# A change to a kernel

A Trainium2 kernel in Tile for eight cores. Each change is traced through the code before it is run; then its result is given, and at the end why.

## The inputs

From the reference program:

~~~python
kernel_name = 'mk_seq_preln_d1_jaxref_r8_197ccc'
~~~

The reference program's inputs, by name, type and shape, before any split over the cores:

~~~text
L0_attn_x: bfloat16 [4, 1024, 128]
L0_attn_Wq: bfloat16 [128, 512]
L0_attn_Wkv: bfloat16 [128, 1024]
L0_attn_Wout: bfloat16 [512, 128]
L0_attn_lambda_q1: bfloat16 [32]
L0_attn_lambda_k1: bfloat16 [32]
L0_attn_lambda_q2: bfloat16 [32]
L0_attn_lambda_k2: bfloat16 [32]
L0_attn_gamma: bfloat16 [64]
L0_ffn_sim_matrix: bfloat16 [128, 16]
L0_ffn_gates: bfloat16 [16]
L0_ffn_q_proj: bfloat16 [16, 128, 64]
L0_ffn_k_proj: bfloat16 [16, 128, 64]
L0_ffn_v_proj: bfloat16 [16, 128, 64]
L0_ffn_o_proj: bfloat16 [16, 64, 128]
~~~

## The kernel

This version passes the check below.

~~~python
import math
from collections import deque
from contextlib import ExitStack
import numpy as np
import concourse.bass as bass
import concourse.tile as tile
from concourse import mybir
from concourse.libnrt import (
    PhysicalAddress,
    get_dma_mask_from_physical,
    logical_to_physical_core_id,
)
F32 = mybir.dt.float32
BF = mybir.dt.bfloat16
AF = mybir.ActivationFunctionType
OP = mybir.AluOpType
LAMBDA_INIT = 0.8 - 0.6 * math.exp(-0.3 * 1)
NPASS = 4
NEG = -1e30
BIG = 1e30
def input_shard_spec():
    return {}
def _phys(arm, rank):
    first = arm.logical - arm.logical % 8
    return logical_to_physical_core_id(first + rank, arm.node_id_4, trn_type="TRN2")
def kernel(tc, ins, outs):
    nc = tc.nc
    out = outs[0]
    x = ins["L0_attn_x"]
    with ExitStack() as es:
        const = es.enter_context(tc.sbuf_pool(name="const", bufs=1))
        work = es.enter_context(tc.sbuf_pool(name="work", bufs=2))
        fwork = es.enter_context(tc.sbuf_pool(name="fwork", bufs=3))
        ppool = es.enter_context(tc.sbuf_pool(name="ppool", bufs=4))
        psS = es.enter_context(tc.psum_pool(name="psS", bufs=3))
        psA = es.enter_context(tc.psum_pool(name="psA", bufs=1))
        psM = es.enter_context(tc.psum_pool(name="psM", bufs=1))
        def sbank(shape, dt, name):
            return psS.tile(shape, dt, name=name, tag="S")
        def mbank(shape, dt, name):
            return psM.tile(shape, dt, name=name, tag="m")
        pid = nc.sync.partition_id()
        bidx = pid // 2
        par = pid % 2
        x5 = x.rearrange("b (i p two) c -> b two p i c", i=4, two=2, p=128)
        xq = const.tile([128, 4, 128], BF, name="xq")
        xo = const.tile([128, 4, 128], BF, name="xo")
        src = x5[bass.ds(bidx, 1), bass.ds(par, 1)].rearrange("b t p i c -> (b t p) i c")
        nc.sync.dma_start(out=xq[:], in_=src)
        src = x5[bass.ds(bidx, 1), bass.ds(1 - par, 1)].rearrange("b t p i c -> (b t p) i c")
        nc.sync.dma_start(out=xo[:], in_=src)
        wq = const.tile([128, 512], BF, name="wq")
        wkv = const.tile([128, 1024], BF, name="wkv")
        nc.scalar.dma_start(out=wq[:], in_=ins["L0_attn_Wq"][:, :])
        nc.scalar.dma_start(out=wkv[:], in_=ins["L0_attn_Wkv"][:, :])
        ptab = nc.inline_tensor(
            np.stack([np.full((128,), NEG, np.float32), np.zeros((128,), np.float32)]),
            name="ptab",
        )
        pb32 = const.tile([128, 128], F32, name="pb32")
        nc.sync.dma_start(
            out=pb32[:], in_=ptab[bass.ds(par, 1), :].rearrange("a c -> (a c)").partition_broadcast(128)
        )
        lamv = const.tile([128, 4, 32], BF, name="lamv")
        for i, n in enumerate(["q1", "k1", "q2", "k2"]):
            nc.sync.dma_start(
                out=lamv[:, i, :], in_=ins["L0_attn_lambda_" + n][:].partition_broadcast(128)
            )
        gcol = const.tile([128, 1], BF, name="gcol")
        for i in range(2):
            nc.sync.dma_start(
                out=gcol[64 * i : 64 * i + 64, :], in_=ins["L0_attn_gamma"][:].unsqueeze(1)
            )
        wout = const.tile([128, 4, 128], BF, name="wout")
        nc.sync.dma_start(
            out=wout[:], in_=ins["L0_attn_Wout"].rearrange("(a p) c -> p a c", p=128)
        )
        simt = const.tile([128, 16], BF, name="simt")
        nc.sync.dma_start(out=simt[:], in_=ins["L0_ffn_sim_matrix"][:, :])
        gat = const.tile([128, 16], BF, name="gat")
        nc.sync.dma_start(out=gat[:], in_=ins["L0_ffn_gates"][:].partition_broadcast(128))
        wqk2 = const.tile([128, 16, 2, 64], BF, name="wqk2")
        wv2 = const.tile([128, 16, 64], BF, name="wv2")
        wo2 = const.tile([128, 8, 128], BF, name="wo2")
        nc.sync.dma_start(out=wqk2[:, :, 0, :], in_=ins["L0_ffn_q_proj"].rearrange("e c d -> c e d"))
        nc.sync.dma_start(out=wqk2[:, :, 1, :], in_=ins["L0_ffn_k_proj"].rearrange("e c d -> c e d"))
        nc.sync.dma_start(out=wv2[:], in_=ins["L0_ffn_v_proj"].rearrange("e c d -> c e d"))
        nc.sync.dma_start(
            out=wo2[:],
            in_=ins["L0_ffn_o_proj"].rearrange("e d c -> (e d) c").rearrange("(j p) c -> p j c", p=128),
        )
        ident = const.tile([128, 128], BF, name="ident")
        epsc = const.tile([128, 2], F32, name="epsc")
        def act_pow(out, in_, expo, bias=0.0, scale=1.0):
            nc.scalar.activation(out, in_, AF.Ln, bias=bias, scale=scale)
            nc.scalar.activation(out, out, AF.Exp, scale=expo)
        ones = const.tile([128, 128], BF, name="ones")
        hmask = const.tile([128, 2], F32, name="hmask")
        V = const.tile([128, 8, 8, 65], BF, name="V")
        gath = [const.tile([128, 8, 128], BF, name=f"gath{p}") for p in range(NPASS)]
        kv = [const.tile([128, 256], BF, name=f"kv{p}") for p in range(NPASS)]
        kvr = [const.tile([128, 256], BF, name=f"kvr{p}") for p in range(NPASS)]
        trib = const.tile([128, 128], BF, name="trib")
        sel = const.tile([16, 16, 128], BF, name="sel")
        sel2 = const.tile([16, 8, 2, 64], BF, name="sel2")
        def early_consts():
            nc.vector.memset(ident[:], 0.0)
            nc.vector.memset(ones[:], 1.0)
            for g in range(4):
                nc.vector.memset(hmask[32 * g : 32 * g + 32, g % 2 : g % 2 + 1], 1.0)
                nc.vector.memset(hmask[32 * g : 32 * g + 32, 1 - g % 2 : 2 - g % 2], 0.0)
            nc.gpsimd.affine_select(
                out=ident[:], in_=ident[:], compare_op=OP.not_equal, fill=1.0, base=0,
                pattern=[[-1, 128]], channel_multiplier=1,
            )
            nc.scalar.preload_act_table_set("natural_log_exp_and_others")
            nc.vector.memset(epsc[:, 0:1], 1e-5)
            nc.vector.memset(epsc[:, 1:2], 1e-30)
            nc.gpsimd.memset(V[:, :, :, 64:65], 1.0)
        def late_consts():
            nc.gpsimd.memset(trib[:], 0.0)
            nc.gpsimd.affine_select(
                out=trib[:], in_=trib[:], compare_op=OP.is_ge, fill=NEG, base=0,
                pattern=[[1, 128]], channel_multiplier=-1,
            )
            nc.gpsimd.memset(sel[:], 0.0)
            nc.gpsimd.affine_select(
                out=sel[:], in_=sel[:], compare_op=OP.not_equal, fill=1.0, base=0,
                pattern=[[-1, 16], [0, 128]], channel_multiplier=1,
            )
            nc.gpsimd.memset(sel2[:], 0.0)
            nc.gpsimd.affine_select(
                out=sel2[:], in_=sel2[:], compare_op=OP.not_equal, fill=1.0, base=0,
                pattern=[[-2, 8], [-1, 2], [0, 64]], channel_multiplier=1,
            )
            for p in range(NPASS):
                nc.gpsimd.memset(kv[p][64:128, 128:256], 0.0)
        rwd = [nc.dram_tensor(f"rwd{p}", [16, 128], BF) for p in range(NPASS - 1)]
        hT = const.tile([128, 8, 128], BF, name="hT")
        tp8 = psA.tile([128, 8, 128], BF, name="tp8", tag="acc")
        def ln_stats(xt, st, mv, rstd, i0):
            for i in range(i0, i0 + 2):
                nc.vector.bn_stats(out=st[:, i, :], in_=xt[:, i, :])
            for i in range(i0, i0 + 2):
                nc.vector.bn_aggr(out=mv[:, i, :], in_=st[:, i, :])
            act_pow(rstd[:, i0 : i0 + 2], mv[:, i0 : i0 + 2, 1], -0.5, bias=epsc[:, 0:1])
        def ln_tiles(half):
            return [
                const.tile([128, 4, 6], F32, name=f"st{half}"),
                const.tile([128, 4, 2], F32, name=f"mv{half}"),
                const.tile([128, 4], F32, name=f"rstd{half}"),
            ]
        def ln_apply(xt, half, mv, rstd, h, i):
            nc.vector.tensor_scalar(
                h[:, i, :], xt[:, i, :], mv[:, i, 0:1], rstd[:, i : i + 1],
                op0=OP.subtract, op1=OP.mult,
            )
            nc.tensor.transpose(tp8[:, 4 * half + i, :], h[:, i, :], ident[:])
        def ht_evac(b0, n, eng):
            eng(hT[:, b0 : b0 + n, :], tp8[:, b0 : b0 + n, :])
        QT = [const.tile([128, 2, 4, 128], BF, name=f"QT{p}") for p in range(NPASS)]
        KT = [const.tile([128, 8, 128], BF, name=f"KT{c}") for c in range(4)]
        def proj_q(ps, p, c0):
            for c in range(c0, c0 + 2):
                nc.tensor.matmul(
                    ps[:, c - c0, :], wq[:, c * 128 : c * 128 + 128], hT[:, p, :],
                    start=True, stop=True, skip_group_check=True,
                )
        def proj_kx(ps, c, b0, n):
            nc.tensor.matmul(
                ps, wkv[:, c * 128 : c * 128 + 128],
                hT[:, b0 : b0 + n, :].rearrange("c b t -> c (b t)"), start=True, stop=True,
                skip_group_check=True,
            )
        def evac_kx(ps, c, b0, n):
            nc.vector.tensor_copy(KT[c][:, b0 : b0 + n, :].rearrange("p a t -> p (a t)"), ps)
        def proj_vx(ps, c, b0, n):
            for kk in range(n):
                nc.tensor.matmul(
                    ps[:, kk * 128 : kk * 128 + 128], hT[:, b0 + kk, :],
                    wkv[:, 512 + c * 128 : 512 + c * 128 + 128],
                    start=True, stop=True, skip_group_check=True,
                )
        def evac_vx(ps, c, b0, n):
            nc.vector.tensor_copy(
                V[:, b0 : b0 + n, 2 * c : 2 * c + 2, 0:64],
                ps.rearrange("p (k h d) -> p k h d", k=n, h=2),
            )
        accS = [const.tile([128, 8, 2, 65], F32, name=f"accS{i}") for i in range(2)]
        Ss = {}
        Ps = {}
        accs = [None]
        def qk(n, j):
            p, c = UNITS[n // 2]
            g = n % 2
            S = sbank([128, 2, 512], F32, "S")
            Ss[n, j] = S
            for kk in range(4):
                for b in range(2):
                    rows = slice(64 * b, 64 * b + 64)
                    nc.tensor.matmul(
                        S[:, b, kk * 128 : kk * 128 + 128], KT[c][rows, 4 * g + kk, :],
                        QT[p][rows, j, c, :], start=True, stop=True, skip_group_check=True,
                    )
        def ex(n, j):
            P = ppool.tile([128, 2, 4, 128], BF, name="P")
            Ps[n, j] = P
            S = Ss.pop((n, j))
            nc.scalar.activation(
                P[:].rearrange("p b m q -> p b (m q)"), S[:], AF.Exp, scale=32.0 ** -0.5
            )
        def pvmm(n, j):
            p, c = UNITS[n // 2]
            g = n % 2
            P = Ps.pop((n, j))
            if g == 0 and j == 0:
                t = psA.tile([128, 512], F32, name="acc", tag="acc")
                accs[0] = t[:, 0:260].rearrange("p (b j d) -> p b j d", b=2, j=2)
            for b in range(2):
                for kk in range(4):
                    nc.tensor.matmul(
                        accs[0][:, b, j, :], P[:, b, kk, :], V[:, 4 * g + kk, 2 * c + b, :],
                        start=(g == 0 and j == 0 and b == 0 and kk == 0),
                        stop=(g == 1 and kk == 3), skip_group_check=True,
                    )
        early_consts()
        for p in range(NPASS):
            nc.vector.memset(gath[p][:], 0.0)
        groups = [list(range(8))]
        cc = es.enter_context(
            tc.collective(
                replica_groups=groups,
                shared_outs=[t[:] for t in gath] + [t[:] for t in kvr],
                sems=2 * NPASS,
            )
        )
        def arms():
            return tc.SwitchCoreId([mybir.EngineType.Pool], n=256)
        def send(dst_ap, src_ap, arm, rank, sem):
            ph = _phys(arm, rank)
            pa = PhysicalAddress.from_phys(ph)
            mask = get_dma_mask_from_physical(arm.pa.phys, ph)
            cc.remote_dma(
                dst_ap, src_ap, remote_sem=sem, pid=pa.pnc, routing_id=arm.pa.rid,
                dma_engine_mask=mask,
            )
        def n_engines(arm, src_rank, dst_rank):
            return bin(get_dma_mask_from_physical(_phys(arm, src_rank), _phys(arm, dst_rank))).count("1")
        nlam = const.tile([128, 1], F32, name="nlam")
        woutg = const.tile([128, 4, 128], BF, name="woutg")
        simn = const.tile([128, 16], BF, name="simn")
        sig = const.tile([128, 16], F32, name="sig")
        parb = const.tile([128, 128], BF, name="parb")
        def derived():
            lprod = const.tile([128, 2, 32], F32, name="lprod")
            nc.vector.tensor_tensor(lprod[:, 0, :], lamv[:, 0, :], lamv[:, 1, :], OP.mult)
            nc.vector.tensor_tensor(lprod[:, 1, :], lamv[:, 2, :], lamv[:, 3, :], OP.mult)
            lsum = const.tile([128, 2], F32, name="lsum")
            nc.vector.tensor_reduce(lsum[:], lprod[:], mybir.AxisListType.X, OP.add)
            lexp = const.tile([128, 2], F32, name="lexp")
            yield -2
            nc.scalar.activation(lexp[:], lsum[:], AF.Exp)
            yield -3
            nc.vector.tensor_tensor(nlam[:], lexp[:, 1:2], lexp[:, 0:1], OP.subtract)
            nc.vector.tensor_scalar(nlam[:], nlam[:], -LAMBDA_INIT, None, op0=OP.add)
            gsc = const.tile([128, 1], F32, name="gsc")
            nc.vector.tensor_scalar(gsc[:], gcol[:], 1.0 - LAMBDA_INIT, None, op0=OP.mult)
            nc.vector.tensor_scalar(woutg[:], wout[:], gsc[:], None, op0=OP.mult)
            sgx = const.tile([128, 16], F32, name="sgx")
            nc.vector.tensor_scalar(sgx[:], gat[:], -1.0, 80.0, op0=OP.mult, op1=OP.min)
            yield -2
            nc.scalar.activation(sgx[:], sgx[:], AF.Exp)
            sqf = const.tile([128, 16], F32, name="sqf")
            nc.vector.tensor_tensor(sqf[:], simt[:], simt[:], OP.mult)
            sq = const.tile([128, 16], BF, name="sq")
            nc.vector.tensor_copy(sq[:], sqf[:])
            yield 2
            cps = mbank([128, 16], F32, "cps")
            nc.tensor.matmul(cps[:], ones[:], sq[:], start=True, stop=True)
            cn = const.tile([128, 16], F32, name="cn")
            nc.vector.tensor_scalar(cn[:], cps[:], 1e-24, None, op0=OP.max)
            nc.vector.tensor_scalar(sgx[:], sgx[:], 1.0, None, op0=OP.add)
            nc.vector.reciprocal(sig[:], sgx[:])
            yield -2
            act_pow(cn[:], cn[:], -0.5)
            yield -3
            nc.vector.tensor_tensor(simn[:], simt[:], cn[:], OP.mult)
            pd = const.tile([128, 128], F32, name="pd")
            nc.vector.tensor_tensor(pd[:], ident[:], pb32[:], OP.mult)
            nc.vector.tensor_tensor(parb[:], trib[:], pd[:], OP.add)
            yield 1
        def projq_gen(p):
            ps = mbank([128, 4, 128], F32, "pq")
            proj_q(ps[:, 0:2, :], p, 0)
            proj_q(ps[:, 2:4, :], p, 2)
            for j in range(2):
                nc.vector.tensor_scalar(
                    QT[p][:, j, :, :], ps[:], hmask[:, j : j + 1], None, op0=OP.mult
                )
            yield 2
        attn_n = [const.tile([128, 8, 64], BF, name=f"attn_n{i}") for i in range(2)]
        def norm(p, h0, G, tail):
            A = accS[p % 2]
            eng = nc.vector if tail else nc.gpsimd
            O1 = A[:, h0 : h0 + G, 0, 0:64]
            O2 = A[:, h0 : h0 + G, 1, 0:64]
            r = work.tile([128, G, 2], F32, name=f"r{G}")
            nc.vector.reciprocal(r[:], A[:, h0 : h0 + G, :, 64])
            nc.vector.tensor_scalar(r[:, :, 1], r[:, :, 1], nlam[:], None, op0=OP.mult)
            att = work.tile([128, G, 64], F32, name=f"att{G}")
            t2 = work.tile([128, G, 64], F32, name=f"t2{G}")
            eng.tensor_tensor(att[:], O1, r[:, :, 0:1].to_broadcast([128, G, 64]), OP.mult)
            eng.tensor_tensor(t2[:], O2, r[:, :, 1:2].to_broadcast([128, G, 64]), OP.mult)
            eng.tensor_tensor(att[:], att[:], t2[:], OP.add)
            eng.tensor_tensor(t2[:], att[:], att[:], OP.mult)
            yield -5
            ms = work.tile([128, G], F32, name=f"ms{G}")
            nc.vector.tensor_reduce(ms[:], t2[:], mybir.AxisListType.X, OP.add)
            yield -2
            act_pow(ms[:], ms[:], 0.5, bias=epsc[:, 1:2], scale=1.0 / 64.0)
            yield -2
            nc.vector.tensor_scalar(ms[:], ms[:], 1e-8, None, op0=OP.add)
            nc.vector.reciprocal(ms[:], ms[:])
            nc.vector.tensor_tensor(
                attn_n[p % 2][:, h0 : h0 + G, :], att[:],
                ms[:].unsqueeze(2).to_broadcast([128, G, 64]), OP.mult,
            )
            yield 1
        x1s = {}
        done, sent, stored, kvdone = [], [], [], []
        ov = out.rearrange("b (i p two) c -> i p b (two c)", i=4, two=2, p=128)
        def recv(arm, q):
            cc.wait_inc(
                cc.sems[NPASS + q], sum(n_engines(arm, r, 0) for r in range(1, 8)),
                acquire=[gath[q][:]],
            )
        def store(q):
            nc.sync.dma_start(
                out=ov[q], in_=gath[q][:].rearrange("p (b two) c -> p b (two c)", two=2)
            )
        def ffn(p, tail):
            def bank(shape, dt, name):
                return sbank(shape, dt, name) if tail else mbank(shape, dt, name)
            an = attn_n[p % 2][:].rearrange("p h d -> p (h d)")
            x1 = fwork.tile([128, 128], F32, name="x1")
            tp = bank([128, 4, 128], BF, "atp")
            for ch in range(4):
                nc.tensor.transpose(tp[:, ch, :], an[:, ch * 128 : ch * 128 + 128], ident[:])
            aT = fwork.tile([128, 4, 128], BF, name="aT")
            nc.vector.tensor_copy(aT[:], tp[:])
            yield 1
            op = bank([128, 128], F32, "op")
            for ch in range(4):
                nc.tensor.matmul(op[:], aT[:, ch, :], woutg[:, ch, :], start=(ch == 0), stop=(ch == 3))
            nc.vector.tensor_tensor(x1[:], op[:], xq[:, p, :], OP.add)
            st = fwork.tile([128, 6], F32, name="st2")
            nc.vector.bn_stats(out=st[:], in_=x1[:])
            mv = fwork.tile([128, 2], F32, name="mv2")
            nc.vector.bn_aggr(out=mv[:], in_=st[:])
            rs = fwork.tile([128, 2], F32, name="rs")
            if tail:
                act_pow(rs[:, 0:1], mv[:, 1:2], -0.5, bias=epsc[:, 0:1])
                rsq = fwork.tile([128, 1], F32, name="rsq")
                nc.vector.tensor_tensor(rsq[:], rs[:, 0:1], rs[:, 0:1], OP.mult)
                nc.vector.scalar_tensor_tensor(
                    rs[:, 1:2], mv[:, 1:2], 128.0, rsq[:], op0=OP.mult, op1=OP.mult
                )
                nc.vector.tensor_scalar(rs[:, 1:2], rs[:, 1:2], 1e-24, None, op0=OP.max)
                act_pow(rs[:, 1:2], rs[:, 1:2], -0.5)
            else:
                rcp = fwork.tile([128, 1], F32, name="rcp")
                nc.vector.tensor_scalar(rs[:, 0:1], mv[:, 1:2], 1e-5, None, op0=OP.add)
                nc.vector.reciprocal(rcp[:], rs[:, 0:1])
                nc.vector.scalar_tensor_tensor(
                    rs[:, 1:2], mv[:, 1:2], 128.0, rcp[:], op0=OP.mult, op1=OP.mult
                )
                nc.vector.tensor_scalar(rs[:, 1:2], rs[:, 1:2], 1e-24, None, op0=OP.max)
                yield -2
                act_pow(rs[:], rs[:], -0.5)
                yield -2
            h2 = fwork.tile([128, 128], BF, name="h2")
            nc.vector.tensor_scalar(
                h2[:], x1[:], mv[:, 0:1], rs[:, 0:1], op0=OP.subtract, op1=OP.mult
            )
            yield 1
            tp = bank([128, 128], BF, "h2t")
            nc.tensor.transpose(tp[:], h2[:], ident[:])
            h2T = fwork.tile([128, 128], BF, name="h2T")
            nc.vector.tensor_copy(h2T[:], tp[:])
            yield 1
            lg = bank([128, 16], F32, "lg")
            nc.tensor.matmul(lg[:], h2T[:], simn[:], start=True, stop=True)
            L = fwork.tile([128, 24], F32, name="L")
            nc.vector.memset(L[:, 16:24], NEG)
            nc.vector.scalar_tensor_tensor(
                L[:, 0:16], lg[:], rs[:, 1:2], sig[:], op0=OP.mult, op1=OP.subtract
            )
            mx = fwork.tile([128, 8], F32, name="mx")
            nc.vector.max(out=mx[:], in_=L[:, 0:16])
            ia = fwork.tile([128, 2], F32, name="ia")
            nc.vector.tensor_scalar(ia[:, 0:1], mx[:, 0:1], 0.0, None, op0=OP.is_le)
            nc.vector.tensor_scalar(ia[:, 1:2], mx[:, 0:1], 0.0, None, op0=OP.max)
            w = fwork.tile([128, 16], F32, name="w")
            nc.vector.tensor_scalar(
                w[:], L[:, 0:16], 0.0, ia[:, 1:2], op0=OP.max, op1=OP.subtract
            )
            tk = fwork.tile([128, 8], F32, name="tk")
            nc.vector.memset(tk[:, 2:8], NEG)
            nc.vector.tensor_copy(tk[:, 0:2], mx[:, 0:2])
            rp = fwork.tile([128, 24], F32, name="rp")
            nc.vector.match_replace(
                out=rp[:], in_to_replace=tk[:], in_values=L[:], imm_value=BIG
            )
            mk = fwork.tile([128, 16], F32, name="mk")
            nc.vector.tensor_scalar(
                mk[:], rp[:, 0:16], BIG, ia[:, 0:1], op0=OP.is_equal, op1=OP.mult
            )
            nc.vector.scalar_tensor_tensor(
                mk[:], L[:, 0:16], 0.0, mk[:], op0=OP.is_gt, op1=OP.max
            )
            yield -2
            nc.scalar.activation(w[:], w[:], AF.Exp)
            yield -2
            ws = fwork.tile([128, 1], F32, name="ws")
            nc.vector.scalar_tensor_tensor(
                w[:], w[:], 1.0, mk[:], op0=OP.mult, op1=OP.mult, accum_out=ws[:]
            )
            nc.vector.reciprocal(ws[:], ws[:])
            rw = fwork.tile([128, 16], BF, name="rw")
            nc.vector.tensor_scalar(rw[:], w[:], ws[:], None, op0=OP.mult)
            yield 1
            tr = bank([16, 128], BF, "tr")
            nc.tensor.transpose(tr[:], rw[:], ident[:])
            rwT = fwork.tile([16, 128], BF, name="rwT")
            nc.vector.tensor_copy(rwT[:], tr[:])
            yield 1
            hsT = fwork.tile([128, 16, 128], BF, name="hsT")
            rwb2 = fwork.tile([128, 8, 128], BF, name="rwb2")
            if tail:
                for e0 in range(0, 16, 4):
                    ps = bank([128, 4, 128], F32, "rwb")
                    for e in range(4):
                        nc.tensor.matmul(ps[:, e, :], sel[:, e0 + e, :], rwT[:], start=True, stop=True)
                    nc.vector.tensor_tensor(
                        hsT[:, e0 : e0 + 4, :], ps[:],
                        h2T[:].unsqueeze(1).to_broadcast([128, 4, 128]), OP.mult,
                    )
                for e0 in range(0, 8, 4):
                    ps = bank([128, 4, 128], F32, "rwb")
                    for e in range(4):
                        nc.tensor.matmul(
                            ps[:, e, :], sel2[:, e0 + e, :, :].rearrange("p a d -> p (a d)"), rwT[:],
                            start=True, stop=True,
                        )
                    nc.scalar.copy(rwb2[:, e0 : e0 + 4, :], ps[:])
            else:
                nc.sync.dma_start(out=rwd[p][:, :], in_=rwT[:])
                rwb = fwork.tile([128, 16, 128], BF, name="rwbS")
                nc.sync.dma_start(
                    out=rwb[:].rearrange("p e t -> p (e t)"),
                    in_=rwd[p][:, :].rearrange("e t -> (e t)").partition_broadcast(128),
                )
                rv = rwd[p][:, :].rearrange("(j two) t -> two j t", two=2)
                for k in range(2):
                    nc.sync.dma_start(
                        out=rwb2[64 * k : 64 * k + 64, :, :], in_=rv[k].partition_broadcast(64)
                    )
                yield -7
                for e0 in range(0, 16, 8):
                    nc.vector.tensor_tensor(
                        hsT[:, e0 : e0 + 8, :], rwb[:, e0 : e0 + 8, :],
                        h2T[:].unsqueeze(1).to_broadcast([128, 8, 128]), OP.mult,
                    )
                    yield (-1 if e0 == 0 else 1)
            kq = bank([128, 192], F32, "kq")
            for e in range(16):
                nc.tensor.matmul(
                    kq[:, 0:128], wqk2[:, e, :, :].rearrange("p a d -> p (a d)"), hsT[:, e, :],
                    start=(e == 0), stop=(e == 15), skip_group_check=True,
                )
            if not tail:
                yield 1
            for e in range(16):
                nc.tensor.matmul(
                    kq[:, 128:192], hsT[:, e, :], wv2[:, e, :],
                    start=(e == 0), stop=(e == 15), skip_group_check=True,
                )
            q2T = fwork.tile([128, 128], BF, name="q2T")
            nc.vector.tensor_copy(kv[p][0:64, 128:256], kq[64:128, 0:128])
            nc.vector.tensor_copy(
                kv[p][:, 0:128].rearrange("p (a d) -> p a d", a=2),
                kq[:, 128:192].unsqueeze(1).to_broadcast([128, 2, 64]),
            )
            nc.vector.tensor_copy(q2T[:], kq[:, 0:128])
            unsent = [q for q in done if q not in sent]
            for arm in arms():
                me = arm.logical % 8
                send(kvr[p][:], kv[p][:], arm, me ^ 1, cc.sems[p])
                if me != 0:
                    for q in unsent:
                        send(gath[q][:, me, :], gath[q][:, 0, :], arm, 0, cc.sems[NPASS + q])
                elif tail:
                    for q in sent:
                        recv(arm, q)
            if tail:
                for q in sent:
                    store(q)
                stored.extend(sent)
            sent.extend(unsent)
            yield -3
            cc.wait_inc(cc.sems[p], 16, acquire=[kvr[p][:]])
            kvdone.append(p)
            while any(q not in kvdone for q in range(p)):
                yield 1
            blocks = [(kv, p)] + [(s_, j) for j in range(p) for s_ in (kv, kvr)] + [(kvr, p)]
            nb_ = len(blocks)
            P2 = fwork.tile([128, 8, 128], BF, name="P2")
            S2t = {}
            CH = 4
            chunks = [blocks[i : i + CH] for i in range(0, nb_ - 1, CH)]
            if len(chunks[-1]) and chunks[-1][-1] == (kvr, p):
                chunks[-1] = chunks[-1][:-1]
            chunks.append([(kvr, p)])
            bi = 0
            for ch in chunks:
                if not ch:
                    continue
                S2 = bank([128, CH * 128], F32, "S2")
                for k, (s_, j) in enumerate(ch):
                    diag = j == p
                    nc.tensor.matmul(
                        S2[:, k * 128 : k * 128 + 128], s_[j][:, 128:256], q2T[:],
                        start=True, stop=True, skip_group_check=True,
                    )
                    if diag:
                        nc.tensor.matmul(
                            S2[:, k * 128 : k * 128 + 128], ident[:],
                            (trib if s_ is kv else parb)[:], start=False, stop=True,
                            skip_group_check=True,
                        )
                nc.scalar.activation(
                    P2[:, bi : bi + len(ch), :].rearrange("p a q -> p (a q)"),
                    S2[:, 0 : len(ch) * 128], AF.Exp, scale=0.125,
                )
                bi += len(ch)
                yield 1
            pv = bank([128, 130], F32, "pv")
            for bi, (s_, j) in enumerate(blocks):
                nc.tensor.matmul(
                    pv[:, 0:128], s_[j][:, 0:128], P2[:, bi, :],
                    start=(bi == 0), stop=(bi == nb_ - 1), skip_group_check=True,
                )
                nc.tensor.matmul(
                    pv[:, 128:129], P2[:, bi, :], ones[:, 0:1],
                    start=False, stop=(bi == nb_ - 1), skip_group_check=True,
                )
            rl = fwork.tile([128, 1], F32, name="rl")
            pvb = fwork.tile([128, 128], BF, name="pvb")
            nc.vector.tensor_copy(pvb[:], pv[:, 0:128])
            nc.vector.reciprocal(rl[:], pv[:, 128:129])
            mxT = fwork.tile([128, 8, 128], BF, name="mxT")
            for e0 in range(0, 8, 4):
                nc.vector.tensor_tensor(
                    mxT[:, e0 : e0 + 4, :], rwb2[:, e0 : e0 + 4, :],
                    pvb[:].unsqueeze(1).to_broadcast([128, 4, 128]), OP.mult,
                )
            yield 1
            o2 = bank([128, 128], F32, "o2")
            for j in range(8):
                nc.tensor.matmul(
                    o2[:], mxT[:, j, :], wo2[:, j, :], start=(j == 0), stop=(j == 7)
                )
            ob = gath[p][:, 0, :]
            nc.vector.scalar_tensor_tensor(ob, o2[:], rl[:], x1[:], op0=OP.mult, op1=OP.add)
            done.append(p)
            while tail and len(done) < NPASS:
                yield 1
            if tail:
                for arm in arms():
                    me = arm.logical % 8
                    for q in range(NPASS):
                        if me != 0 and q not in sent:
                            send(gath[q][:, me, :], gath[q][:, 0, :], arm, 0, cc.sems[NPASS + q])
                    for q in range(NPASS):
                        if me == 0 and q not in stored:
                            recv(arm, q)
                for q in range(NPASS):
                    if q not in stored:
                        store(q)
            yield 1
        bg = []
        def hook():
            used = False
            for g in list(bg):
                g[0] -= 1
                if g[0] <= 0 and not (used and g[2]):
                    try:
                        used = used or g[2]
                        lag = next(g[1])
                        g[0] = abs(lag)
                        g[2] = lag > 0
                    except StopIteration:
                        bg.remove(g)
        def add(g, psum=True, front=False):
            e = [0, g, psum]
            bg.insert(0, e) if front else bg.append(e)
            return e
        def kv_gens():
            yield from projq_gen(1)
            for c in range(1, 4):
                for g in range(2):
                    ps = mbank([128, 512], F32, "pk")
                    proj_kx(ps[:], c, 4 * g, 4)
                    evac_kx(ps[:], c, 4 * g, 4)
                    yield 1
                    ps = mbank([128, 512], F32, "pvv")
                    proj_vx(ps[:], c, 4 * g, 4)
                    evac_vx(ps[:], c, 4 * g, 4)
                    yield 1
        UNITS = [(0, 0), (1, 0), (0, 1), (1, 1), (0, 2), (0, 3), (1, 2), (1, 3)]
        UNITS += [(2, c) for c in range(4)] + [(3, c) for c in range(4)]
        E = mybir.EngineType
        LASTT = {1: (0, 4), 2: (4, 2), 3: (6, 2)}
        LAST = {1: (0, 4), 3: (4, 4)}
        with tc.manual_schedule(engines={E.PE, E.Activation, E.DVE, E.Pool}):
            st0, mv0, rstd0 = ln_tiles(0)
            st1, mv1, rstd1 = ln_tiles(1)
            h0 = const.tile([128, 4, 128], BF, name="h0")
            h1 = const.tile([128, 4, 128], BF, name="h1")
            ln_stats(xq, st0, mv0, rstd0, 0)
            ln_stats(xq, st0, mv0, rstd0, 2)
            ln_apply(xq, 0, mv0, rstd0, h0, 0)
            ln_apply(xq, 0, mv0, rstd0, h0, 1)
            ht_evac(0, 2, nc.scalar.copy)
            ln_stats(xo, st1, mv1, rstd1, 0)
            ln_apply(xq, 0, mv0, rstd0, h0, 2)
            ln_apply(xq, 0, mv0, rstd0, h0, 3)
            ht_evac(2, 2, nc.scalar.copy)
            qps = sbank([128, 2, 512], F32, "qps")
            kps = sbank([128, 2, 512], F32, "kps")
            proj_q(qps[:, 0, 0:256].rearrange("p (c t) -> p c t", c=2), 0, 0)
            proj_q(qps[:, 0, 256:512].rearrange("p (c t) -> p c t", c=2), 0, 2)
            proj_kx(kps[:, 0, 0:256], 0, 0, 2)
            proj_kx(kps[:, 0, 256:512], 0, 2, 2)
            proj_vx(qps[:, 1, :], 0, 0, 4)
            def qevac(j, c0, n):
                nc.scalar.activation(
                    QT[0][:, j, c0 : c0 + n, :].rearrange("p c t -> p (c t)"),
                    qps[:, 0, c0 * 128 : (c0 + n) * 128], AF.Identity, scale=hmask[:, j : j + 1],
                )
            qevac(0, 0, 1)
            qevac(1, 0, 1)
            evac_kx(kps[:, 0, :], 0, 0, 4)
            qk(0, 0)
            ln_stats(xo, st1, mv1, rstd1, 2)
            qevac(0, 1, 3)
            qevac(1, 1, 3)
            ln_apply(xo, 1, mv1, rstd1, h1, 0)
            ln_apply(xo, 1, mv1, rstd1, h1, 1)
            ht_evac(4, 2, nc.vector.tensor_copy)
            ln_apply(xo, 1, mv1, rstd1, h1, 2)
            ln_apply(xo, 1, mv1, rstd1, h1, 3)
            ht_evac(6, 2, nc.vector.tensor_copy)
            ex(0, 0)
            proj_kx(kps[:, 1, 0:256], 0, 4, 2)
            proj_kx(kps[:, 1, 256:512], 0, 6, 2)
            evac_kx(kps[:, 1, :], 0, 4, 4)
            qk(0, 1)
            evac_vx(qps[:, 1, :], 0, 0, 4)
            vps = mbank([128, 512], F32, "vps")[:]
            proj_vx(vps, 0, 4, 4)
            evac_vx(vps, 0, 4, 4)
            late_consts()
            add(kv_gens())
            add(derived(), False)
            NR = 8 * NPASS
            norms = {p: [] for p in range(NPASS)}
            def chain(p, c, others):
                yield from norm(p, *LAST[c], False)
                while any(o in bg for o in others):
                    yield -1
                yield from ffn(p, False)
            def evac_acc(n):
                p, c = UNITS[n // 2]
                if n % 2 == 0:
                    return
                nc.vector.tensor_copy(accS[p % 2][:, 2 * c : 2 * c + 2, :, :], accs[0])
                if p == NPASS - 1:
                    if c in LASTT:
                        for _ in norm(p, *LASTT[c], True):
                            pass
                elif c == 3:
                    add(chain(p, c, norms[p]), False)
                elif c in LAST:
                    norms[p].append(add(norm(p, *LAST[c], False), False, True))
            for n in range(NR):
                p, c = UNITS[n // 2]
                g = n % 2
                if n > 0:
                    ex(n, 0)
                ex(n, 1)
                if n + 1 < NR:
                    qk(n + 1, 0)
                    qk(n + 1, 1)
                if c == 0 and g == 0 and p in (2 - 1, 2):
                    add(projq_gen(p + 1), True, True)
                if g == 1:
                    hook()
                    pvmm(n - 1, 1)
                    pvmm(n, 0)
                    hook()
                else:
                    if n > 0:
                        pvmm(n - 1, 1)
                        evac_acc(n - 1)
                    hook()
                    pvmm(n, 0)
                    hook()
            pvmm(NR - 1, 1)
            evac_acc(NR - 1)
        bg.append([0, ffn(NPASS - 1, True), True])
        while bg:
            for g in list(bg) + bg[:-1]:
                try:
                    next(g[1])
                except StopIteration:
                    if g in bg:
                        bg.remove(g)
~~~

## The check

Each version is built for the chip and then run in the instruction-level simulator with its race detector on. The run must end, and the outputs must be finite and agree with the reference within bounds. A version can fail by a data race, a semaphore race, a deadlock, NaN or inf, wrong values, a read of memory that it has not written, or a refusal by the build. The simulator fills memory that was never written with NaN and refuses most reads of bytes that still belong to an earlier tile. Tile gives a tile its slot at its first write; tiles of one tag take their slots in the order in which the code first writes them, while other ready work may be reordered; a deadlock over slots is found when the kernel is built. The race detector takes semaphore waits and drains, with what follows from them, as order. Queue order serves between TensorE's matmuls and transposes, except in the row-tile case below; on another engine it does not order a compute instruction's write after an earlier compute instruction's read, whatever the distance. It also counts as data races, when nothing orders them, two engines on one PSUM bank and 32-partition quadrant, reads included; two matmuls from different row tiles of one tiling mode into one bank and quadrant; and two Pool instructions in which different Q7 cores both read or both write the same 16 partitions, the cores being counted from each operand's start partition. A wait on an engine's compute instruction covers its earlier compute instructions. Most reads of SBUF or PSUM bytes last written under another tensor's name are refused, padding included.

## Change 1, to the kernel above

~~~diff
--- before.py
+++ after.py
@@ -33,12 +33,11 @@
         fwork = es.enter_context(tc.sbuf_pool(name="fwork", bufs=3))
         ppool = es.enter_context(tc.sbuf_pool(name="ppool", bufs=4))
         psS = es.enter_context(tc.psum_pool(name="psS", bufs=3))
-        psA = es.enter_context(tc.psum_pool(name="psA", bufs=1))
-        psM = es.enter_context(tc.psum_pool(name="psM", bufs=1))
+        psA = es.enter_context(tc.psum_pool(name="psA", bufs=2))
         def sbank(shape, dt, name):
             return psS.tile(shape, dt, name=name, tag="S")
         def mbank(shape, dt, name):
-            return psM.tile(shape, dt, name=name, tag="m")
+            return psA.tile(shape, dt, name=name, tag="acc")
         pid = nc.sync.partition_id()
         bidx = pid // 2
         par = pid % 2
@@ -708,14 +707,12 @@
                     hook()
                     pvmm(n - 1, 1)
                     pvmm(n, 0)
-                    hook()
                 else:
                     if n > 0:
                         pvmm(n - 1, 1)
                         evac_acc(n - 1)
-                    hook()
                     pvmm(n, 0)
-                    hook()
+                hook()
             pvmm(NR - 1, 1)
             evac_acc(NR - 1)
         bg.append([0, ffn(NPASS - 1, True), True])
~~~

### Trace

1. The hunks in order.
 - Pools: `psM` goes, `psA` becomes `bufs=2`, and `mbank` now takes tag `"acc"` from `psA`. The accumulator, `tp8` and every `mbank` tile share two slots. PSUM total: `psS` 3 x 2 banks plus 2 banks, as before.
 - Main loop: for odd n, one `hook()` runs before the two `pvmm` calls and one after, as before. For even n, the `hook()` between `evac_acc(n - 1)` and `pvmm(n, 0)` is gone and one is left at the end. Two iterations now make 3 hooks, formerly 4.

2. Space and bank size. `tp8` is 8 x 128 x 2 = 2048 bytes, `pq`, `pk` and `pvv` are 512 fp32 = 2048 bytes, and `acc` is 2048 bytes. Each fits one bank. The sum of 8 banks is exactly the PSUM the Trainium skill states (PSUM page), and it is unchanged.

3. Can the shared tag block itself? `tp8` and `vps` come first, and `tp8` is last read by `ht_evac(6, 2, ...)`. Then `acc` is first written in `pvmm(0, 0)`, and H1 writes `pq`. Slots come from a free pool, so while `acc` holds one, `pq`, `pk` and `pvv` use the other, each evacuated inside its own generator step. `kq` lives over a `yield 1`, but with one live accumulator that makes two. At an even n, `evac_acc(n - 1)` is issued before `pvmm(n, 0)`, so the old accumulator's slot comes free without needing a later TensorE instruction. No cycle shows under free-pool allocation.

4. Hook numbering after the change: n=0 has H1; n=1 has H2, H3; n=2 has H4; n=3 has H5, H6; n=4 has H7; n=5 has H8, H9. In each iteration `qk(n + 1, 0)` is issued before that iteration's hooks. Do the background writes of `KT` still come ahead of their readers?

5. First trips. `bg` starts as `[kv_gens, derived]`.
 - H1: `projq_gen(1)` writes `QT[1]` and yields 2. `qk(2, ...)` is issued in n=1, after H1, so `QT[1]` is ready for it.
 - H2: the counter goes to 1, nothing from `kv_gens`.
 - H3: counter 0, so `pk` for c=1, g=0 writes `KT[1][:, 0:4]`; yield 1.

6. At n=2, `UNITS[1]` is (1, 0), so `add(projq_gen(p + 1), True, True)` puts `projq_gen(2)` in front of `kv_gens` before H4.
 - H4: `projq_gen(2)` runs, `used` is True, it yields 2. `kv_gens` has counter 0 but is stopped by `not (used and g[2])`.
 - H5: `projq_gen(2)` counts to 1. `kv_gens` runs `pvv` for c=1, g=0.
 - H6: `projq_gen(2)` reaches 0; `used = used or g[2]` is set before `next` raises StopIteration, so `kv_gens` is stopped again.
 - H7: `kv_gens` finally runs `pk` for c=1, g=1, whose `evac_kx` writes `KT[1][:, 4:8]`.

7. The readers. `qk(4, ...)` is issued in n=3 after H4 and reads `KT[1]` blocks 0 to 3, written at H3: in time. `qk(5, ...)` is issued in n=4, before H7. `UNITS[2]` is (0, 1) and g=1, so `KT[c][rows, 4 * g + kk, :]` reads `KT[1]` blocks 4 to 7. Their only writer is the H7 `evac_kx`, traced afterwards. `KT[1]` is a `const` tile without a memset, so these bytes hold nothing written. A dependency tracker can only order the later write behind this read.

8. Is the hook numbering at fault rather than the code? The same walk with two hooks per iteration: H5 `projq_gen(2)`, H6 `pk` c=1 g=1, H7 blocked, H8 `pvv`; `qk(5)` follows H8. There the order holds, so the removed even-n hook is what pushes the write too late.

9. Remaining places. From H8: `pvv` c=1 g=1 (before `pvmm(5, 0)` in n=5, which follows H8), c=2 at H9 to H12, c=3 at H13 to H16. `qk(8)` follows H10, `qk(9)` H12, `qk(10)` H13, `qk(11)` H15, each at or after its `pk` at H9, H11, H13, H15. `pvmm(11, 0)` follows H17, after H16. `derived` writes `nlam` at H6, while `norm` first runs at H10. Only `qk(5)` is early.

10. Weighing. The early read is fixed by trace order, so it occurs on every schedule. A slot deadlock at build would come earlier, but step 3 finds none. NaN in scores would be the consequence, yet the read of unwritten `KT[1][:, 4:8]` is met first. The forecast is a failure by a read of memory never written.

Verdict before the run: it reads memory that it has not written, or goes out of bounds (chance of passing: 4 in 100).

### Result

The version read memory that it had not written, or went out of bounds.

~~~text
concourse.bass_interp.WorkerFailure: Worker process crashed during simulation: 1 (exit code 1), 2 (exit code 1), 3 (exit code 1), 4 (exit code 1), 5 (exit code 1), 6 (exit code 1), 7 (exit code 1), 8 (exit code 1)
Worker 1 raised RuntimeError: Attempt to read data for sbuf tensor KT1_172 (id: 45) accessed memory that's uninitialized
(The other workers' errors are in this exception's `raised`, and on stderr.)
~~~

## Trying a fix

Steps 6 and 7 found this fault: KT1 in the message is KT[1], whose blocks 4 to 7 qk(5) reads before H7 writes them. Projq_gen(2), added at n=2, takes H4 and H6; QT[2] is first needed by qk(16), so it can start at n=6.

~~~diff
--- before.py
+++ after.py
@@ -702,5 +702,5 @@
                     qk(n + 1, 0)
                     qk(n + 1, 1)
-                if c == 0 and g == 0 and p in (2 - 1, 2):
+                if n in (6, 16):
                     add(projq_gen(p + 1), True, True)
                 if g == 1:
~~~

kv_gens now writes KT[1] blocks 4 to 7 at H5, before qk(5). Projq_gen(2) takes H10 and H12, and the c=2 and c=3 writes still precede their readers. The shared tag holds at most two live tiles. The risk is that 48 hooks leave three chains beside the tail ffn, so its x1 is a fourth tile on three slots; it is outside manual_schedule and no chain depends on it, so it should merely wait. Chance of passing: 80 in 100.

The patched version passed the check.

The run confirms that starting `projq_gen(2)` at n=6 removes the early read; the build found no slot deadlock with the later writers, and the patched version was not run on a chip. It cures the fault: `evac_kx` moves to H5, one hook ahead of the last hook before `qk(5, 0)`. The shared tag and the three hooks stay. It gives up the early start of `QT[2]`, now at H10. An extra `hook()` at n=2 would be another place, at the cost of part of the change.

## Why change 1 failed

The deciding rule comes from the code's trace order: a write traced later cannot feed an earlier read, since a dependency can only hold that write behind the read. Before the change four hooks per two iterations put the write of `KT[1]` blocks 4 to 7 at H6, and `qk(5, 0)` followed H8. On a chip the matmul would score against leftover SBUF bytes (not run).

The trace in hindsight. Steps 6 and 7 decided it and hold: H6 is spent on the finishing `projq_gen(2)`, and `qk(5, ...)` is issued before H7. The counts of steps 8 and 9 also hold. Step 3 rested on free-pool allocation and did not trace other background PSUM writers across the `yield 1` inside `kq`. It also pairs `kq` with a live accumulator, which does not occur in the loop as traced: the first chain starts at H19, its lags bring it to `kq` no earlier than H49, and the loop has 48 hooks. The failing run reached the simulator, so its build found no slot deadlock. The patched version passed with the shared tag and the removed hook in place, so the check found no second fault in it.

To carry over. When a change removes calls that step background generators, recount which call runs each producer, including calls spent on a generator that merely ends, and compare that with the issue point of every reader of its tile.
